# A change to a kernel

A Trainium2 kernel in Tile for eight cores. Each change is traced through the code before it is run; then its result is given, and at the end why.

## The inputs

From the reference program:

~~~python
kernel_name = 'mk_flamingo_gated_d1_seqx_r4_e72141'
~~~

The reference program's inputs, by name, type and shape, before any split over the cores:

~~~text
x: bfloat16 [8, 512, 256]
ctx_512: bfloat16 [8, 1601, 128]
g_xattn: bfloat16 [1]
g_ffn: bfloat16 [1]
L0_xattn_Wk: bfloat16 [256, 256]
L0_xattn_bk: bfloat16 [256]
L0_xattn_Wq: bfloat16 [256, 256]
L0_xattn_bq: bfloat16 [256]
L0_xattn_Wv: bfloat16 [256, 256]
L0_xattn_bv: bfloat16 [256]
L0_xattn_Wck: bfloat16 [128, 256]
L0_xattn_bck: bfloat16 [256]
L0_xattn_Wcq: bfloat16 [256, 256]
L0_xattn_bcq: bfloat16 [256]
L0_xattn_Wcv: bfloat16 [128, 256]
L0_xattn_bcv: bfloat16 [256]
L0_xattn_Wp: bfloat16 [256, 256]
L0_xattn_bp: bfloat16 [256]
L0_ffn_router_W: bfloat16 [2, 256, 6]
L0_ffn_router_b: bfloat16 [2, 6]
L0_ffn_gate_bias: bfloat16 [2, 6]
L0_ffn_exp_Wup: bfloat16 [6, 256, 256]
L0_ffn_exp_bup: bfloat16 [6, 256]
L0_ffn_exp_Wg: bfloat16 [6, 256, 256]
L0_ffn_exp_bg: bfloat16 [6, 256]
L0_ffn_exp_Wdown: bfloat16 [6, 256, 256]
L0_ffn_exp_bdown: bfloat16 [6, 256]
L0_ffn_share_Wup: bfloat16 [256, 512]
L0_ffn_share_bup: bfloat16 [512]
L0_ffn_share_Wg: bfloat16 [256, 256]
L0_ffn_share_bg: bfloat16 [256]
L0_ffn_share_Wdown: bfloat16 [256, 256]
L0_ffn_share_bdown: bfloat16 [256]
L0_ffn_norm_w: bfloat16 [2, 256]
~~~

## The kernel

This version passes the check below.

~~~python
import concourse.bass as bass
from concourse import mybir
BF = mybir.dt.bfloat16
F32 = mybir.dt.float32
I32 = mybir.dt.int32
H16 = mybir.dt.float16
F32R = mybir.dt.float32r
AF = mybir.ActivationFunctionType
OP = mybir.AluOpType
AX = mybir.AxisListType
PSUM = bass.MemoryType.PSUM
T = 512
NK = 1601
NKT = 13
SAFE2 = (60.0 / 0.25) ** 2
H = 16
E = 6
def input_shard_spec():
    b = ("core_a", "core_b", "hbm")
    return {"x": (b, None, None), "ctx_512": (b, None, None)}
def kernel(tc, ins, outs):
    nc = tc.nc
    out = outs[0]
    ctxs = []
    def pool(**kw):
        c = tc.tile_pool(**kw)
        p = c.__enter__()
        ctxs.append(c)
        return p
    cst = pool(name="cst", bufs=1)
    wrk = pool(name="wrk", bufs=2)
    pp = pool(name="pp", bufs=5)
    ps_s = pool(name="ps_s", bufs=2, space=PSUM)
    ps_a = pool(name="ps_a", bufs=1, space=PSUM)
    ps_m = pool(name="ps_m", bufs=2, space=PSUM)
    def mm_tile(shape, dt=F32):
        return ps_m.tile(shape, dt, name="mm", tag="mm")
    ident = cst.tile([128, 128], BF, name="ident")
    nc.gpsimd.memset(ident[:], 0.0)
    nc.gpsimd.affine_select(out=ident[:], in_=ident[:], compare_op=OP.not_equal, fill=1.0, base=0,
                            pattern=[[-1, 128]], channel_multiplier=1)
    rows1 = cst.tile([8, 128], BF, name="rows1")
    ctx_sb = cst.tile([128, NKT, 128], BF, name="ctx_sb")
    nc.vector.memset(ctx_sb[:, 12, :], 0.0)
    identh = cst.tile([128, 128], H16, name="identh")
    nc.gpsimd.memset(identh[:], 0.0)
    nc.gpsimd.affine_select(out=identh[:], in_=identh[:], compare_op=OP.not_equal, fill=1.0, base=0,
                            pattern=[[-1, 128]], channel_multiplier=1)
    ones_r = cst.tile([1, 128], H16, name="ones_r")
    nc.vector.memset(ones_r[:], 1.0)
    zrow = cst.tile([1, 512], BF, name="zrow")
    nc.vector.memset(zrow[:], 0.0)
    blk = cst.tile([128, 8], F32, name="blk")
    nc.vector.tensor_reduce(blk[:], ident[:].rearrange("p (a b) -> p a b", b=16), op=OP.add, axis=AX.X)
    blkw = cst.tile([128, 216], BF, name="blkw")
    nc.gpsimd.memset(blkw[:], 0.0)
    ones32 = cst.tile([32, 128], BF, name="ones32")
    nc.vector.memset(ones32[:], 1.0)
    ysB = cst.tile([128, 2, 256], H16, name="ysB")
    x_sb = cst.tile([128, 4, 256], BF, name="x_sb")
    xv = ins["x"][0, :, :].rearrange("(t p) c -> p t c", p=128)
    nc.sync.dma_start(out=x_sb[:, 0:2, :], in_=xv[:, 0:2, :])
    cv = ins["ctx_512"][0, :, :]
    def load_w(name, rows=256, cols=256, eng=None):
        t = cst.tile([128, rows // 128, cols], BF, name="w_" + name)
        (eng or nc.sync).dma_start(out=t[:], in_=ins[name][:, :].rearrange("(c p) n -> p c n", p=128))
        return t
    cvt = cv[0:1536, :].rearrange("(t p) c -> p t c", p=128)
    nc.sync.dma_start(out=ctx_sb[:, 0:4, :], in_=cvt[:, 0:4, :])
    wck = load_w("L0_xattn_Wck", rows=128, eng=nc.scalar)
    wcq = load_w("L0_xattn_Wcq", eng=nc.scalar)
    for i, n in enumerate(("bq", "bcq", "bk", "bck")):
        nc.scalar.dma_start(out=rows1[2 * i:2 * i + 2, :], in_=ins["L0_xattn_" + n][:].rearrange("(g p) -> g p", g=2))
    wcv = load_w("L0_xattn_Wcv", rows=128)
    for t in range(4, 12, 4):
        nc.sync.dma_start(out=ctx_sb[:, t:t + 4, :], in_=cvt[:, t:t + 4, :])
    nc.sync.dma_start(out=ctx_sb[0:65, 12, :], in_=cv[1536:1601, :])
    wq = load_w("L0_xattn_Wq")
    wk = load_w("L0_xattn_Wk")
    wv = load_w("L0_xattn_Wv")
    nc.sync.dma_start(out=x_sb[:, 2:4, :], in_=xv[:, 2:4, :])
    wp = load_w("L0_xattn_Wp")
    rows2 = cst.tile([34, 128], BF, name="rows2")
    ld = nc.sync.dma_start
    ld(out=rows2[0:12, :], in_=ins["L0_ffn_exp_bup"][:, :].rearrange("e (c p) -> (e c) p", p=128))
    ld(out=rows2[12:24, :], in_=ins["L0_ffn_exp_bg"][:, :].rearrange("e (c p) -> (e c) p", p=128))
    ld(out=rows2[24:28, :], in_=ins["L0_ffn_share_bup"][:].rearrange("(c p) -> c p", p=128))
    ld(out=rows2[28:30, :], in_=ins["L0_ffn_share_bg"][:].rearrange("(c p) -> c p", p=128))
    ld(out=rows2[30:32, :], in_=ins["L0_xattn_bv"][:].rearrange("(c p) -> c p", p=128))
    ld(out=rows2[32:34, :], in_=ins["L0_xattn_bcv"][:].rearrange("(c p) -> c p", p=128))
    bprow = cst.tile([1, 256], BF, name="bprow")
    ld(out=bprow[:], in_=ins["L0_xattn_bp"][:].unsqueeze(0))
    bdn = cst.tile([8, 256], BF, name="bdn")
    ld(out=bdn[0:6, :], in_=ins["L0_ffn_exp_bdown"][:, :])
    ld(out=bdn[6:7, :], in_=ins["L0_ffn_share_bdown"][:].unsqueeze(0))
    ld(out=bdn[7:8, :], in_=ins["L0_ffn_share_bdown"][:].unsqueeze(0))
    gts = cst.tile([128, 2], BF, name="gts")
    ld(out=gts[:, 0:1], in_=ins["g_xattn"][:].partition_broadcast(128))
    ld(out=gts[:, 1:2], in_=ins["g_ffn"][:].partition_broadcast(128))
    rbb = cst.tile([128, 2, 2, 6], BF, name="rbb")
    ld(out=rbb[:, :, 0, :], in_=ins["L0_ffn_router_b"][:, :].partition_broadcast(128))
    ld(out=rbb[:, :, 1, :], in_=ins["L0_ffn_gate_bias"][:, :].partition_broadcast(128))
    nwb = cst.tile([128, 2, 256], BF, name="nwb")
    ld(out=nwb[:], in_=ins["L0_ffn_norm_w"][:, :].partition_broadcast(128))
    rw = cst.tile([128, 2, 2, 6], BF, name="rw")
    ld(out=rw[:], in_=ins["L0_ffn_router_W"][:, :, :].rearrange("j (c p) e -> p j c e", p=128))
    pt = mm_tile([128, 16], BF)
    nc.tensor.transpose(pt[:, 0:8], rows1[:], ident[0:8, 0:8])
    bqk = cst.tile([128, 8], F32, name="bqk")
    nc.vector.tensor_copy(bqk[:], pt[:, 0:8])
    def rsqrt(dst, src, n, tag):
        hb = wrk.tile([128, n], F32, name="rs_h", tag="rs_h" + tag)
        nc.vector.tensor_scalar(hb[:], src, -0.5, None, op0=OP.mult)
        i = wrk.tile([128, n], I32, name="rs_i", tag="rs_i" + tag)
        nc.vector.tensor_scalar(i[:], src.bitcast(I32), 1, None, op0=OP.logical_shift_right)
        nc.vector.tensor_scalar(i[:], i[:], -1.0, float(0x5F3759DF), op0=OP.mult, op1=OP.add)
        y = i[:].bitcast(F32)
        for it in range(2):
            t = wrk.tile([128, n], F32, name="rs_t", tag="rs_t" + tag)
            nc.vector.tensor_tensor(t[:], y, y, op=OP.mult)
            nc.vector.tensor_tensor(t[:], t[:], hb[:], op=OP.mult)
            o = dst if it == 1 else wrk.tile([128, n], F32, name="rs_y", tag="rs_y" + tag)[:]
            nc.vector.scalar_tensor_tensor(o, t[:], 1.5, y, op0=OP.add, op1=OP.mult)
            y = o
    def layernorm(dsts, srcs, tag):
        n = len(srcs)
        mv = wrk.tile([128, n, 2], F32, name="ln_mv", tag="ln_mv" + tag)
        for i in range(n):
            st = wrk.tile([128, 6], F32, name="ln_st", tag="ln_st")
            nc.vector.bn_stats(st[:], srcs[i])
            nc.vector.bn_aggr(mv[:, i, :], st[:])
        ve = wrk.tile([128, n], F32, name="ln_ve", tag="ln_ve" + tag)
        nc.vector.tensor_scalar(ve[:], mv[:, :, 1], 1e-5, None, op0=OP.add)
        r = wrk.tile([128, n], F32, name="ln_r", tag="ln_r" + tag)
        rsqrt(r[:], ve[:], n, tag)
        for i in range(n):
            nc.vector.tensor_scalar(dsts[i], srcs[i], mv[:, i, 0:1], r[:, i:i + 1], op0=OP.subtract, op1=OP.mult)
    xn = cst.tile([128, 4, 256], H16, name="xn")
    xnT = cst.tile([128, 2, T], H16, name="xnT")
    def ln_half(ch, eng):
        ts = range(2 * ch, 2 * ch + 2)
        layernorm([xn[:, t, :] for t in ts], [x_sb[:, t, :] for t in ts], "a")
        ptx = mm_tile([128, 2, 256], H16)
        for c in range(2):
            for u, t in enumerate(ts):
                nc.tensor.transpose(ptx[:, c, 128 * u:128 * u + 128], xn[:, t, 128 * c:128 * c + 128], identh[:])
        eng(xnT[:, :, 256 * ch:256 * ch + 256], ptx[:])
    ctxT = cst.tile([128, NKT * 128], BF, name="ctxT")
    def ctx_t(q, eng):
        n = 4 if q < 3 else 1
        ptx = mm_tile([128, 512], BF)
        for t in range(n):
            nc.tensor.transpose(ptx[:, 128 * t:128 * t + 128], ctx_sb[:, 4 * q + t, :], ident[:])
        eng(ctxT[:, 512 * q:512 * q + 128 * n], ptx[:, 0:128 * n])
    ctx_t(0, nc.scalar.copy)
    ln_half(0, nc.vector.tensor_copy)
    identf = cst.tile([128, 128], F32, name="identf")
    nc.gpsimd.tensor_copy(identf[:], identh[:])
    nc.gpsimd.tensor_copy(blkw[:, 104:112], blk[:])
    nc.gpsimd.memset(ysB[:], 0.0)
    def vec_bias(dst, src, col):
        nc.vector.tensor_scalar(dst, src, bqk[:, col:col + 1], None, op0=OP.add)
    def act_bias(dst, src, col):
        nc.scalar.activation(dst, src, AF.Identity, bias=bqk[:, col:col + 1])
    qz = {k: [cst.tile([128, 2, 8, 256], H16, name=f"qz{k}{G}") for G in range(2)] for k in "sc"}
    kT = {"s": [cst.tile([128, T], H16, name=f"kT{G}") for G in range(2)],
          "c": [cst.tile([128, NKT * 128], H16, name=f"ckT{G}") for G in range(2)]}
    for G in range(2):
        nc.gpsimd.memset(kT["c"][G][:, NK:], 0.0)
    vS = cst.tile([128, 4, H, 17], H16, name="vS")
    vC = cst.tile([128, NKT, H, 17], H16, name="vC")
    nc.gpsimd.memset(vS[:, :, :, 16], 1.0)
    nc.gpsimd.memset(vC[:, :, :, 16], 1.0)
    qraw = {k: [cst.tile([128, T], H16, name=f"q{k}{G}") for G in range(2)] for k in "sc"}
    def proj_x(w, G, ch, bi, dst, evac=None):
        p = mm_tile([128, 256])
        for c in range(2):
            nc.tensor.matmul(p[:], w[:, c, 128 * G:128 * G + 128], xnT[:, c, 256 * ch:256 * ch + 256],
                             start=(c == 0), stop=(c == 1))
        (evac or vec_bias)(dst[:, 256 * ch:256 * ch + 256], p[:], bi + G)
    def proj_q(kind, G, ch, evac=None):
        w, bi = (wq, 0) if kind == "s" else (wcq, 2)
        proj_x(w, G, ch, bi, qraw[kind][G], evac)
    def mask_q(kind, G, ch, heads):
        for h in heads:
            nc.vector.tensor_scalar(qz[kind][G][:, ch, h, :], qraw[kind][G][:, 256 * ch:256 * ch + 256],
                                    blk[:, h:h + 1], None, op0=OP.mult)
    def proj_k(G, ch, evac=None):
        proj_x(wk, G, ch, 4, kT["s"][G], evac)
    def proj_ck(G, q, evac=None):
        n = 512 if q < 3 else NK - 1536
        p = mm_tile([128, 512])
        nc.tensor.matmul(p[:, 0:n], wck[:, 0, 128 * G:128 * G + 128], ctxT[:, 512 * q:512 * q + n], start=True, stop=True)
        (evac or vec_bias)(kT["c"][G][:, 512 * q:512 * q + n], p[:, 0:n], 6 + G)
    def proj_vs(ch):
        t = 2 * ch
        p = mm_tile([128, 2, 256])
        for u in range(2):
            for c in range(2):
                nc.tensor.matmul(p[:, u, :], xnT[:, c, 128 * (t + u):128 * (t + u) + 128], wv[:, c, :],
                                 start=(c == 0), stop=(c == 1))
        nc.vector.tensor_copy(vS[:, t:t + 2, :, 0:16], p[:].rearrange("p t (h d) -> p t h d", d=16))
    def proj_vc(t):
        m = min(2, NKT - t)
        p = mm_tile([128, 2, 256])
        for u in range(m):
            nc.tensor.matmul(p[:, u, :], ctxT[:, 128 * (t + u):128 * (t + u) + 128], wcv[:, 0, :], start=True, stop=True)
        nc.vector.tensor_copy(vC[:, t:t + m, :, 0:16], p[:, 0:m, :].rearrange("p t (h d) -> p t h d", d=16))
    def need_scores(kind, kt):
        if kind == "c" and kt % 4 == 0:
            if kt == 0:
                proj_q("c", 0, 0, act_bias)
                mask_q("c", 0, 0, range(4))
                proj_ck(0, 0, act_bias)
                ctx_t(1, nc.vector.tensor_copy)
            else:
                if kt < 12:
                    ctx_t(kt // 4 + 1, nc.vector.tensor_copy)
                proj_ck(0, kt // 4)
        elif kind == "s" and kt == 0:
            proj_q("s", 0, 0)
            mask_q("s", 0, 0, range(4))
            proj_k(0, 0)
    def need_pv(kind, kt):
        if kind == "c" and kt % 2 == 0:
            proj_vc(kt)
        elif kind == "s" and kt == 0:
            proj_vs(0)
    flag_i = cst.tile([1, 1], I32, name="flag_i")
    flag_m = cst.tile([128, 1], I32, name="flag_m")
    flag_v = []
    def phase_a_fill():
        yield
        yield
        weight_loads()
        mask_q("c", 0, 0, range(4, 8))
        yield
        proj_q("c", 1, 0)
        mask_q("c", 1, 0, range(4))
        yield
        proj_ck(1, 0)
        yield
        mask_q("c", 1, 0, range(4, 8))
        yield
        for q in range(1, 4):
            proj_ck(1, q)
            yield
        proj_q("s", 1, 0)
        mask_q("s", 1, 0, range(4))
        yield
        proj_k(1, 0)
        mask_q("s", 1, 0, range(4, 8))
        yield
        ln_half(1, nc.vector.tensor_copy)
        yield
        mask_q("s", 0, 0, range(4, 8))
        yield
        for kind in "cs":
            for G in range(2):
                proj_q(kind, G, 1)
                yield
        for G in range(2):
            proj_k(G, 1)
            yield
        proj_vs(1)
        yield
        pieces = [qraw["s"][0][:], qraw["s"][1][:], qraw["c"][0][:], qraw["c"][1][:], kT["s"][0][:], kT["s"][1][:]]
        for q in range(4):
            n = 512 if q < 3 else NK - 1536
            for G in range(2):
                pieces.append(kT["c"][G][:, 512 * q:512 * q + n])
        npc = len(pieces)
        pn = ps_a.tile([8 * npc, 512], F32, name="pn", tag="z")
        sqs = {}
        masks = [(k, G, hs) for k in "cs" for G in range(2) for hs in (range(4), range(4, 8))]
        for i in range(npc + 2):
            if i < npc:
                sq = wrk.tile([128, 512], BF, name="sq", tag="sq", bufs=3)
                n = pieces[i].shape[-1]
                nc.gpsimd.tensor_tensor(sq[:, 0:n], pieces[i], pieces[i], op=OP.mult)
                sqs[i] = (sq, n)
            if i < len(masks):
                mask_q(masks[i][0], masks[i][1], 1, masks[i][2])
            if i >= 2:
                sq, n = sqs.pop(i - 2)
                o = 8 * (i - 2)
                nc.tensor.matmul(pn[:, 0:n], blkw[:, 104 - o:104 - o + 8 * npc], sq[:, 0:n], start=(i == 2),
                                 stop=(i == npc + 1), skip_group_check=True)
            yield
        nm = wrk.tile([8 * npc, 1], F32, name="nm", tag="nm", bufs=1)
        nc.vector.tensor_reduce(nm[:], pn[:], op=OP.max, axis=AX.X)
        p = mm_tile([1, 8 * npc])
        nc.tensor.matmul(p[:], nm[:], identf[0:8 * npc, 0:8 * npc], start=True, stop=True)
        yield
        row = wrk.tile([1, 14, 8], F32, name="nrow", tag="nrow", bufs=1)
        nc.vector.tensor_copy(row[:, 0:npc, :].rearrange("p a b -> p (a b)"), p[:])
        for i in (8, 10, 12):
            nc.vector.tensor_tensor(row[:, 6:8, :], row[:, 6:8, :], row[:, i:i + 2, :], op=OP.max)
        nc.vector.tensor_tensor(row[:, 0:4, :], row[:, 0:4, :], row[:, 4:8, :], op=OP.mult)
        f1 = wrk.tile([1, 2], BF, name="f1", tag="f1", bufs=1)
        f2 = wrk.tile([1, 1], F32, name="f2", tag="f2", bufs=1)
        nc.vector.tensor_reduce(f2[:], row[:, 0:4, :], op=OP.max, axis=AX.XY)
        nc.vector.tensor_scalar(f2[:], f2[:], SAFE2, None, op0=OP.is_le)
        nc.vector.tensor_scalar(f1[:, 0:1], f2[:], -1.0, 1.0, op0=OP.mult, op1=OP.add)
        nc.vector.tensor_copy(flag_i[:], f1[:, 0:1])
        p = mm_tile([128, 1])
        nc.tensor.matmul(p[:], ones32[0:1, :], f1[:, 0:1], start=True, stop=True)
        nc.vector.tensor_copy(flag_m[:], p[:])
        yield
    bff = cst.tile([128, 34], F32, name="bff")
    bfh = cst.tile([128, 34], F32, name="bfh")
    brow = cst.tile([1, 256], H16, name="brow")
    tg = cst.tile([128, 2], F32, name="tg")
    rwf = cst.tile([128, 2, 2, 6], F32, name="rwf")
    def ffn_prep():
        pt = mm_tile([128, 64], BF)
        nc.tensor.transpose(pt[:, 0:34], rows2[:], ident[0:34, 0:34])
        nc.vector.tensor_copy(bff[:], pt[:, 0:34])
        nc.vector.tensor_scalar(bfh[:], bff[:], 0.5, None, op0=OP.mult)
        yield
        bvs = cst.tile([128, 2], H16, name="bvs")
        nc.vector.tensor_tensor(bvs[:], bff[:, 30:32], bff[:, 32:34], op=OP.add)
        pb = mm_tile([1, 256])
        for c in range(2):
            nc.tensor.matmul(pb[:], bvs[:, c:c + 1], wp[:, c, :], start=(c == 0), stop=(c == 1))
        nc.vector.tensor_tensor(brow[:], pb[:], bprow[:], op=OP.add)
        yield
        nc.scalar.activation(tg[:], gts[:], AF.Tanh)
        nc.gpsimd.tensor_copy(rwf[:], rw[:])
        yield
    def tile_r(name, cols=256):
        return cst.tile([128, 2, cols], F32R, name="w_" + name)
    def load_r(t, name):
        nc.gpsimd.tensor_copy(t[0:1, 0, 0:1], kT["c"][0][0:1, 512:513])
        nc.gpsimd.dma_start(out=t[:], in_=ins[name][:, :].rearrange("(c p) n -> p c n", p=128))
    swup = tile_r("swup", 512)
    swg = tile_r("swg")
    swd = tile_r("swd")
    swdh = tile_r("swdh")
    ew = {}
    for n in ("Wup", "Wg", "Wdown"):
        ew[n] = [cst.tile([128, 2, 256], F32R, name=f"e{n}{e}") for e in range(E)]
    sel = cst.tile([8, 8, 128], H16, name="sel")
    def weight_loads():
        load_r(swup, "L0_ffn_share_Wup")
        load_r(swg, "L0_ffn_share_Wg")
        load_r(swd, "L0_ffn_share_Wdown")
        nc.gpsimd.tensor_scalar(swdh[:], swd[:].bitcast(F32), 0.5, None, op0=OP.mult)
        for e in range(E):
            for n in ("Wup", "Wg", "Wdown"):
                t = ew[n][e]
                nc.gpsimd.tensor_copy(t[0:1, 0, 0:1], kT["c"][0][0:1, 512:513])
                nc.gpsimd.dma_start(out=t[:], in_=ins["L0_ffn_exp_" + n][e, :, :].rearrange("(c p) n -> p c n", p=128))
        nc.gpsimd.memset(sel[:], 0.0)
        nc.gpsimd.affine_select(out=sel[:], in_=sel[:], compare_op=OP.not_equal, fill=1.0, base=0,
                                pattern=[[-1, 8], [0, 128]], channel_multiplier=1)
    every = cst.tile([128, 1, 8, 512], BF, name="every")
    def attention(ch, y, mT=None, first=False):
        q0, W, nt = 256 * ch, 256, 2
        blocks = [("c", kt, q0, W) for kt in range(NKT)]
        for kt in range((q0 + W) // 128):
            qs = max(q0, kt * 128)
            blocks.append(("s", kt, qs, q0 + W - qs))
        items = [(g, *b) for g in range(4) for b in blocks]
        scs, accs = {}, {}
        def scores(i):
            g, kind, kt, qs, w = items[i]
            if first and g == 0:
                need_scores(kind, kt)
            G, hb = g // 2, 4 * (g % 2)
            sc = ps_s.tile([128, 4, 256], F32, name="sc", tag="sc")
            kk = kT[kind][G][:, 128 * kt:128 * kt + 128]
            qq = qz[kind][G][:, ch, :, qs - q0:qs - q0 + w]
            if mT is None:
                for j in range(0, 4, 2):
                    nc.tensor.matmul(sc[:, j:j + 2, 0:w], kk, qq[:, hb + j:hb + j + 2, :], start=True, stop=True)
            else:
                for j in range(4):
                    r = 16 * (kind == "c") + 4 * g + j
                    mrow = wrk.tile([32, 256], BF, name="mrow", tag="mrow")
                    nc.vector.tensor_scalar(mrow[:, 0:w], mT[:, qs:qs + w], identf[0:32, r:r + 1], None, op0=OP.mult)
                    nc.tensor.matmul(sc[:, j, 0:w], kk, qq[:, hb + j, :], start=True, stop=False)
                    nc.tensor.matmul(sc[:, j, 0:w], ones32[:], mrow[:, 0:w], start=False, stop=True)
            scs[i] = sc
        def exps(i):
            g, kind, kt, qs, w = items[i]
            sc = scs.pop(i)
            p = pp.tile([128, 4, 256], BF, name="p", tag="p")
            nc.scalar.activation(p[:, :, 0:w], sc[:, :, 0:w], AF.Exp, scale=0.25)
            if kind == "s" and kt * 128 >= q0:
                nc.gpsimd.affine_select(out=p[:, :, 0:128], in_=p[:, :, 0:128],
                                        pattern=[[0, 4], [1, 128]], base=0, channel_multiplier=-1,
                                        compare_op=OP.is_ge, fill=0.0)
            return p
        def pv(i, p):
            g, kind, kt, qs, w = items[i]
            if first and g == 0:
                need_pv(kind, kt)
            if i % len(blocks) == 0:
                acc = ps_a.tile([128, nt, 2, 4, 17], F32, name="acc", tag="acc")
                ncol = nt * 2 * 4 * 17
                nc.tensor.matmul(acc[:].rearrange("p a b c d -> p (a b c d)"), zrow[:, 0:128], zrow[:, 0:ncol],
                                 start=True, stop=False, skip_group_check=True)
                accs[g] = acc
            acc = accs[g]
            rows = 65 if (kind == "c" and kt == 12) else 128
            v = vS if kind == "s" else vC
            for j in range(4):
                for u in range(w // 128):
                    qt = (qs - q0) // 128 + u
                    nc.tensor.matmul(acc[:, qt, 0 if kind == "s" else 1, j, :],
                                     p[0:rows, j, 128 * u:128 * u + 128],
                                     v[0:rows, kt, 4 * g + j, :],
                                     start=False, stop=False, skip_group_check=True)
            if i % len(blocks) == len(blocks) - 1:
                rc = wrk.tile([128, nt * 8], F32, name="rc", tag="rc")
                af = acc[:].rearrange("p a b c d -> p (a b c) d")
                nc.vector.reciprocal(rc[:], af[:, :, 16])
                ym = wrk.tile([128, nt, 2, 64], F32, name="ym", tag="ym")
                nc.vector.tensor_tensor(ym[:].rearrange("p a b (c d) -> p (a b c) d", d=16), af[:, :, 0:16],
                                        rc[:].unsqueeze(2).to_broadcast([128, nt * 8, 16]), op=OP.mult)
                nc.gpsimd.tensor_tensor(y[:, :, 64 * g:64 * g + 64], ym[:, :, 0, :], ym[:, :, 1, :], op=OP.add)
        scores(0)
        scores(1)
        for i in range(len(items)):
            p = exps(i)
            if i + 2 < len(items):
                scores(i + 2)
            pv(i, p)
            yield
    def row_max():
        mT = cst.tile([32, T], BF, name="mT")
        for qt in range(4):
            m = wrk.tile([128, 32], F32, name="mx", tag="mx", bufs=1)
            for h in range(16):
                G = h // 8
                lq = {k: qz[k][G][:, qt // 2, h % 8, 128 * (qt % 2):128 * (qt % 2) + 128] for k in "sc"}
                n = 128 * qt + 128
                sc = ps_s.tile([128, 4, 256], F32, name="sc", tag="sc")
                s1 = sc[:].rearrange("p a b -> p (a b)")
                nc.tensor.matmul(s1[:, 0:n], lq["s"], kT["s"][G][:, 0:n], start=True, stop=True)
                st = wrk.tile([128, 512], F32, name="mst", tag="yz", bufs=1)
                nc.vector.tensor_copy(st[:, 0:n], s1[:, 0:n])
                nc.gpsimd.affine_select(out=st[:, n - 128:n], in_=st[:, n - 128:n], pattern=[[-1, 128]], base=0,
                                        channel_multiplier=1, compare_op=OP.is_ge, fill=-3.0e38)
                nc.vector.tensor_reduce(m[:, h:h + 1], st[:, 0:n], op=OP.max, axis=AX.X)
                mc = wrk.tile([128, 4], F32, name="mxc", tag="mxc")
                for q in range(4):
                    nq = 512 if q < 3 else NK - 1536
                    if q % 2 == 0:
                        sc = ps_s.tile([128, 4, 256], F32, name="sc", tag="sc")
                        s1 = sc[:].rearrange("p a b -> p (a b)")
                    o = 512 * (q % 2)
                    nc.tensor.matmul(s1[:, o:o + nq], lq["c"], kT["c"][G][:, 512 * q:512 * q + nq], start=True, stop=True)
                    nc.vector.tensor_reduce(mc[:, q:q + 1], s1[:, o:o + nq], op=OP.max, axis=AX.X)
                nc.vector.tensor_reduce(m[:, 16 + h:17 + h], mc[:], op=OP.max, axis=AX.X)
            mb = wrk.tile([128, 32], BF, name="mxb", tag="mxb", bufs=1)
            nc.vector.tensor_scalar(mb[:], m[:], -1.0, None, op0=OP.mult)
            pm = mm_tile([32, 128], BF)
            nc.tensor.transpose(pm[:], mb[:], ident[:])
            nc.vector.tensor_copy(mT[:, 128 * qt:128 * qt + 128], pm[:])
        return mT
    def attn_post(q0, y, res):
        W, nt = 256, 2
        yT = wrk.tile([128, 2, W], H16, name="yT", tag="yT")
        pty = mm_tile([128, 2, W], H16)
        for u in range(nt):
            for c in range(2):
                nc.tensor.transpose(pty[:, c, 128 * u:128 * u + 128], y[:, u, 128 * c:128 * c + 128], identh[:])
        nc.vector.tensor_copy(yT[:], pty[:])
        x1 = wrk.tile([128, nt, 256], F32, name="x1", tag="x1")
        for u in range(nt):
            po = mm_tile([128, 256])
            for c in range(2):
                nc.tensor.matmul(po[:], yT[:, c, 128 * u:128 * u + 128], wp[:, c, :], start=(c == 0), stop=False)
            nc.tensor.matmul(po[:], ones_r[:], brow[:], start=False, stop=True)
            nc.vector.scalar_tensor_tensor(x1[:, u, :], po[:], tg[:, 0:1], x_sb[:, q0 // 128 + u, :],
                                           op0=OP.mult, op1=OP.add)
        xf = wrk.tile([128, nt, 256], F32, name="xf", tag="xf")
        layernorm([xf[:, u, :] for u in range(nt)], [x1[:, u, :] for u in range(nt)], "b")
        res.append((x1, xf))
    def to_T(xf, W):
        nt = W // 128
        xfT = wrk.tile([128, 2, W], F32, name="xfT", tag="xfT", bufs=1)
        xfR = wrk.tile([128, 2, W], F32R, name="xfR", tag="xfR", bufs=1)
        ptx = mm_tile([128, 2, W])
        for u in range(nt):
            for c in range(2):
                nc.tensor.transpose(ptx[:, c, 128 * u:128 * u + 128], xf[:, u, 128 * c:128 * c + 128], identf[:])
        nc.vector.tensor_copy(xfR[:], ptx[:])
        nc.scalar.copy(xfT[:], ptx[:])
        return xfT, xfR
    def ffn(x1, xf, q0, W, ob, tail):
        nt = W // 128
        for j in range(2):
            xfT, xfR = to_T(xf, W)
            pg = mm_tile([128, nt, 8])
            for u in range(nt):
                for c in range(2):
                    nc.tensor.matmul(pg[:, u, 0:6], xfT[:, c, 128 * u:128 * u + 128], rwf[:, j, c, :],
                                     start=(c == 0), stop=(c == 1))
            yield
            gb = wrk.tile([128, nt, 2, 8], F32, name="gb", tag="gb")
            nc.vector.memset(gb[:, :, :, 6:8], -1e30)
            nc.vector.tensor_tensor(gb[:, :, 0, 0:6], pg[:, :, 0:6],
                                    rbb[:, j, 0, :].unsqueeze(1).to_broadcast([128, nt, 6]), op=OP.add)
            nc.vector.tensor_tensor(gb[:, :, 1, 0:6], gb[:, :, 0, 0:6],
                                    rbb[:, j, 1, :].unsqueeze(1).to_broadcast([128, nt, 6]), op=OP.add)
            m8 = wrk.tile([128, nt, 8], F32, name="m8", tag="m8")
            selw = wrk.tile([128, nt, 6], F32, name="selw", tag="selw")
            gm = wrk.tile([128, nt, 6], F32, name="gm", tag="gm")
            sm = wrk.tile([128, nt], F32, name="sm", tag="sm")
            wb = wrk.tile([128, nt, 8], H16, name="wb", tag="wb")
            for u in range(nt):
                nc.vector.max(m8[:, u, :], gb[:, u, 1, :])
                nc.vector.tensor_scalar(selw[:, u, :], gb[:, u, 1, 0:6], m8[:, u, 1:2], 0.5, op0=OP.is_ge, op1=OP.mult)
            nc.vector.tensor_tensor(gm[:], selw[:], gb[:, :, 0, 0:6], op=OP.mult)
            nc.vector.tensor_reduce(sm[:], gm[:], op=OP.add, axis=AX.X)
            nc.vector.tensor_tensor(gm[:], gb[:, :, 0, 0:6], sm[:].unsqueeze(2).to_broadcast([128, nt, 6]), op=OP.subtract)
            nc.scalar.activation(gm[:], gm[:], AF.Tanh)
            nc.vector.scalar_tensor_tensor(wb[:, :, 0:6], gm[:], 1.0, selw[:], op0=OP.add, op1=OP.mult)
            nc.vector.memset(wb[:, :, 6:8], 1.0)
            ptw = mm_tile([8, W], H16)
            for u in range(nt):
                nc.tensor.transpose(ptw[:, 128 * u:128 * u + 128], wb[:, u, :], identh[:])
            wT = wrk.tile([8, W], H16, name="wT", tag="wT")
            nc.vector.tensor_copy(wT[:], ptw[:])
            yield
            wB = wrk.tile([128, E, W], F32, name="wB", tag="wB", bufs=1)
            for e in range(0, E, 2):
                pw = mm_tile([128, 2, W])
                for u in range(2):
                    nc.tensor.matmul(pw[:, u, :], sel[:, e + u, :], wT[:], start=True, stop=True)
                if tail:
                    nc.scalar.copy(wB[:, e:e + 2, :], pw[:])
                else:
                    nc.vector.tensor_scalar(wB[:, e:e + 2, :], pw[:], 0.5, None, op0=OP.mult)
            yield
            z = ps_a.tile([128, nt, 256], F32, name="z", tag="z")
            nc.tensor.matmul(z[:].rearrange("p a b -> p (a b)"), zrow[:, 0:128], zrow[:, 0:nt * 256],
                             start=True, stop=False, skip_group_check=True)
            for u in range(nt):
                nc.tensor.matmul(z[:, u, :], wT[:, 128 * u:128 * u + 128], bdn[:], start=False, stop=False,
                                 skip_group_check=True)
            def wsel(e):
                if e < E:
                    return (lambda hc, ic: ew["Wup"][e][:, hc, 128 * ic:128 * ic + 128],
                            lambda ic, jc: ew["Wg"][e][:, ic, 128 * jc:128 * jc + 128],
                            lambda ic: ew["Wdown"][e][:, ic, :], 2 * e, 12 + 2 * e)
                q = e - E
                return (lambda hc, ic: swup[:, hc, 256 * q + 128 * ic:256 * q + 128 * ic + 128],
                        lambda ic, jc: swg[:, ic, 128 * jc:128 * jc + 128],
                        lambda ic: (swd if tail else swdh)[:, ic, :], 24 + 2 * q, 28)
            def stage_up(e):
                up, gw, dn, bu, bg = wsel(e)
                if tail:
                    sct = ps_s.tile([128, 4, 256], F32, name="sc", tag="sc")
                    ph = sct[:, 0:2, :]
                    pgt = sct[:, 2:4, :]
                else:
                    ph = mm_tile([128, 2, W])[:]
                    pgt = None
                for ic in range(2):
                    for hc in range(2):
                        nc.tensor.matmul(ph[:, ic, :], up(hc, ic), xfR[:, hc, :], start=(hc == 0), stop=(hc == 1))
                hb = wrk.tile([128, 2, W], F32R, name="hb", tag="hb", bufs=3)
                for ic in range(2):
                    nc.vector.tensor_scalar(hb[:, ic, :], ph[:, ic, :], bff[:, bu + ic:bu + ic + 1], None, op0=OP.add)
                hw = None
                if tail and e < E:
                    hw = wrk.tile([128, 2, W], F32, name="gh", tag="gh", bufs=2)
                    nc.gpsimd.tensor_tensor(hw[:], hb[:].bitcast(F32), wB[:, e, :].unsqueeze(1).to_broadcast([128, 2, W]),
                                            op=OP.mult)
                return hb, pgt, hw
            def stage_gate(e, hb, pgt, hw):
                up, gw, dn, bu, bg = wsel(e)
                if pgt is None:
                    pgt = mm_tile([128, 2, W])[:]
                for jc in range(2):
                    for ic in range(2):
                        nc.tensor.matmul(pgt[:, jc, :], gw(ic, jc), hb[:, ic, :], start=(ic == 0), stop=(ic == 1))
                sg = wrk.tile([128, 2, W], F32, name="sg", tag="sg", bufs=2)
                av = wrk.tile([128, 2, W], F32R, name="av", tag="av", bufs=3)
                wbe = wB[:, e, :].unsqueeze(1).to_broadcast([128, 2, W]) if e < E else None
                if tail:
                    for jc in range(2):
                        nc.scalar.activation(sg[:, jc, :], pgt[:, jc, :], AF.Silu, bias=bff[:, bg + jc:bg + jc + 1])
                    nc.vector.tensor_tensor(av[:], sg[:], hw[:] if e < E else hb[:].bitcast(F32), op=OP.mult)
                else:
                    gh = wrk.tile([128, 2, W], F32, name="gh", tag="gh", bufs=2)
                    for jc in range(2):
                        nc.scalar.activation(sg[:, jc, :], pgt[:, jc, :], AF.Tanh, bias=bfh[:, bg + jc:bg + jc + 1], scale=0.5)
                        nc.vector.scalar_tensor_tensor(gh[:, jc, :], pgt[:, jc, :], bff[:, bg + jc:bg + jc + 1],
                                                       hb[:, jc, :].bitcast(F32), op0=OP.add, op1=OP.mult)
                    if e < E:
                        nc.gpsimd.tensor_tensor(gh[:], gh[:], wbe, op=OP.mult)
                    nc.vector.scalar_tensor_tensor(av[:], sg[:], 1.0, gh[:], op0=OP.add, op1=OP.mult)
                return av
            def stage_down(e, av):
                up, gw, dn, bu, bg = wsel(e)
                for u in range(nt):
                    for ic in range(2):
                        nc.tensor.matmul(z[:, u, :], av[:, ic, 128 * u:128 * u + 128], dn(ic), start=False,
                                         stop=False, skip_group_check=True)
            order = [6, 7, 0, 1, 2, 3, 4, 5]
            hbs, avs = {}, {}
            for i in range(len(order) + 2):
                if i < 8:
                    hbs[i] = stage_up(order[i])
                    yield
                if 1 <= i < 9:
                    avs[i - 1] = stage_gate(order[i - 1], *hbs.pop(i - 1))
                    yield
                if i >= 2:
                    stage_down(order[i - 2], avs.pop(i - 2))
                    yield
            yz = wrk.tile([128, nt, 256], F32, name="yz", tag="yz", bufs=1)
            nc.vector.tensor_tensor(yz[:], z[:], xf[:], op=OP.add)
            mv = wrk.tile([128, nt, 2], F32, name="rm_mv", tag="rm_mv")
            for u in range(nt):
                st = wrk.tile([128, 6], F32, name="rm_st", tag="rm_st")
                nc.vector.bn_stats(st[:], yz[:, u, :])
                nc.vector.bn_aggr(mv[:, u, :], st[:])
            ms = wrk.tile([128, nt], F32, name="ms", tag="ms")
            nc.vector.tensor_tensor(ms[:], mv[:, :, 0], mv[:, :, 0], op=OP.mult)
            nc.vector.scalar_tensor_tensor(ms[:], ms[:], 1e-6, mv[:, :, 1], op0=OP.add, op1=OP.add)
            r = wrk.tile([128, nt], F32, name="rm_r", tag="rm_r")
            rsqrt(r[:], ms[:], nt, "c")
            xf = wrk.tile([128, nt, 256], F32, name="xf2", tag=f"xf2{j}", bufs=1)
            for u in range(nt):
                nc.vector.scalar_tensor_tensor(xf[:, u, :], yz[:, u, :], r[:, u:u + 1], nwb[:, j, :],
                                               op0=OP.mult, op1=OP.mult)
        for u in range(nt):
            nc.vector.scalar_tensor_tensor(ob[:, 256 * u:256 * u + 256], xf[:, u, :], tg[:, 1:2], x1[:, u, :],
                                           op0=OP.mult, op1=OP.add)
    def gather(ob, slot, q0, W):
        nt = W // 128
        ev = every[:, slot, :, 0:nt * 256]
        with tc.collective(replica_groups=[list(range(8))], shared_outs=[ev], sems=1) as cc:
            (recv,) = cc.sems
            cc.remote_dma_broadcast_einops(ev, ob[:], remote_sem=recv, repeat="R p f -> S p R f")
            cc.wait_inc(recv, 16, acquire=[ev])
        for b in range(8):
            nc.sync.dma_start(out=out[b, q0:q0 + W, :].rearrange("(u p) c -> p u c", p=128),
                              in_=ev[:, b, :].rearrange("p (u c) -> p u c", c=256))
    def weave(main, fill, ratio):
        credit = 0.0
        alive = True
        for _ in main:
            credit += ratio
            while alive and credit >= 1.0:
                credit -= 1.0
                try:
                    next(fill)
                except StopIteration:
                    alive = False
        if alive:
            for _ in fill:
                pass
    def chain(*gs):
        for g in gs:
            yield from g
    r = []
    y0 = cst.tile([128, 2, 256], H16, name="y0")
    y1 = cst.tile([128, 2, 256], H16, name="y1")
    weave(attention(0, y0, first=True), chain(phase_a_fill(), ffn_prep()), 0.75)
    fl = nc.values_load(flag_i[0:1, 0:1], min_val=0, max_val=1)
    tc.mark_branch_hint_location("safe")
    with tc.If(fl > 0, label="safe", preferred_fallthrough_block=False):
        mT = row_max()
        for _ in attention(0, y0, mT):
            pass
        for _ in attention(1, ysB, mT):
            pass
    attn_post(0, y0, r)
    obs = [cst.tile([128, 512], BF, name=f"ob{i}") for i in range(2)]
    weave(attention(1, y1), ffn(r[0][0], r[0][1], 0, 256, obs[0], False), 0.85)
    gather(obs[0], 0, 0, 256)
    nc.vector.copy_predicated(y1[:], flag_m[:].unsqueeze(2).to_broadcast([128, 2, 256]), ysB[:])
    attn_post(256, y1, r)
    for _ in ffn(r[1][0], r[1][1], 256, 256, obs[1], True):
        pass
    gather(obs[1], 0, 256, 256)
    for c in reversed(ctxs):
        c.__exit__(None, None, None)
~~~

## The check

Each version is built for the chip and then run in the instruction-level simulator with its race detector on. The run must end, and the outputs must be finite and agree with the reference within bounds. A version can fail by a data race, a semaphore race, a deadlock, NaN or inf, wrong values, a read of memory that it has not written, or a refusal by the build. The simulator fills memory that was never written with NaN and refuses most reads of bytes that still belong to an earlier tile. Tile gives a tile its slot at its first write; tiles of one tag take their slots in the order in which the code first writes them, while other ready work may be reordered; a deadlock over slots is found when the kernel is built.

## Change 1, to the kernel above

~~~diff
--- before.py
+++ after.py
@@ -230,9 +230,6 @@
     flag_m = cst.tile([128, 1], I32, name="flag_m")
     flag_v = []
     def phase_a_fill():
-        yield
-        yield
-        weight_loads()
         mask_q("c", 0, 0, range(4, 8))
         yield
         proj_q("c", 1, 0)
@@ -307,6 +304,8 @@
         nc.tensor.matmul(p[:], ones32[0:1, :], f1[:, 0:1], start=True, stop=True)
         nc.vector.tensor_copy(flag_m[:], p[:])
         yield
+        flag_v.append(nc.values_load(flag_i[0:1, 0:1], min_val=0, max_val=1))
+        yield
     bff = cst.tile([128, 34], F32, name="bff")
     bfh = cst.tile([128, 34], F32, name="bfh")
     brow = cst.tile([1, 256], H16, name="brow")
@@ -330,9 +329,10 @@
         yield
     def tile_r(name, cols=256):
         return cst.tile([128, 2, cols], F32R, name="w_" + name)
-    def load_r(t, name):
-        nc.gpsimd.tensor_copy(t[0:1, 0, 0:1], kT["c"][0][0:1, 512:513])
-        nc.gpsimd.dma_start(out=t[:], in_=ins[name][:, :].rearrange("(c p) n -> p c n", p=128))
+    def load_r(t, name, e=None):
+        src = ins[name][:, :] if e is None else ins[name][e, :, :]
+        nc.gpsimd.tensor_copy(t[0:1, 0, 0:1], kT["c"][0][0:1, 0:1])
+        nc.gpsimd.dma_start(out=t[:], in_=src.rearrange("(c p) n -> p c n", p=128))
     swup = tile_r("swup", 512)
     swg = tile_r("swg")
     swd = tile_r("swd")
@@ -343,17 +343,21 @@
     sel = cst.tile([8, 8, 128], H16, name="sel")
     def weight_loads():
         load_r(swup, "L0_ffn_share_Wup")
+        yield
         load_r(swg, "L0_ffn_share_Wg")
+        yield
         load_r(swd, "L0_ffn_share_Wdown")
-        nc.gpsimd.tensor_scalar(swdh[:], swd[:].bitcast(F32), 0.5, None, op0=OP.mult)
+        yield
         for e in range(E):
             for n in ("Wup", "Wg", "Wdown"):
-                t = ew[n][e]
-                nc.gpsimd.tensor_copy(t[0:1, 0, 0:1], kT["c"][0][0:1, 512:513])
-                nc.gpsimd.dma_start(out=t[:], in_=ins["L0_ffn_exp_" + n][e, :, :].rearrange("(c p) n -> p c n", p=128))
-        nc.gpsimd.memset(sel[:], 0.0)
-        nc.gpsimd.affine_select(out=sel[:], in_=sel[:], compare_op=OP.not_equal, fill=1.0, base=0,
-                                pattern=[[-1, 8], [0, 128]], channel_multiplier=1)
+                load_r(ew[n][e], "L0_ffn_exp_" + n, e)
+                yield
+            if e == 0:
+                nc.gpsimd.tensor_scalar(swdh[:], swd[:].bitcast(F32), 0.5, None, op0=OP.mult)
+                nc.gpsimd.memset(sel[:], 0.0)
+                nc.gpsimd.affine_select(out=sel[:], in_=sel[:], compare_op=OP.not_equal, fill=1.0, base=0,
+                                        pattern=[[-1, 8], [0, 128]], channel_multiplier=1)
+                yield
     every = cst.tile([128, 1, 8, 512], BF, name="every")
     def attention(ch, y, mT=None, first=False):
         q0, W, nt = 256 * ch, 256, 2
@@ -643,28 +647,37 @@
         for b in range(8):
             nc.sync.dma_start(out=out[b, q0:q0 + W, :].rearrange("(u p) c -> p u c", p=128),
                               in_=ev[:, b, :].rearrange("p (u c) -> p u c", c=256))
-    def weave(main, fill, ratio):
-        credit = 0.0
-        alive = True
+    def weave(main, *fills):
+        fills = [[g, ratio, -ratio * start] for g, ratio, start in fills]
         for _ in main:
-            credit += ratio
-            while alive and credit >= 1.0:
-                credit -= 1.0
-                try:
-                    next(fill)
-                except StopIteration:
-                    alive = False
-        if alive:
-            for _ in fill:
-                pass
+            for f in fills:
+                if f[0] is None:
+                    continue
+                f[2] += f[1]
+                while f[2] >= 1.0 and f[0] is not None:
+                    f[2] -= 1.0
+                    try:
+                        next(f[0])
+                    except StopIteration:
+                        f[0] = None
+        for f in fills:
+            if f[0] is not None:
+                for _ in f[0]:
+                    pass
     def chain(*gs):
         for g in gs:
             yield from g
     r = []
     y0 = cst.tile([128, 2, 256], H16, name="y0")
     y1 = cst.tile([128, 2, 256], H16, name="y1")
-    weave(attention(0, y0, first=True), chain(phase_a_fill(), ffn_prep()), 0.75)
-    fl = nc.values_load(flag_i[0:1, 0:1], min_val=0, max_val=1)
+    def post_ffn():
+        attn_post(0, y0, r)
+        yield
+        yield from ffn(r[0][0], r[0][1], 0, 256, obs[0], False)
+    PE, POOL = mybir.EngineType.PE, mybir.EngineType.Pool
+    with tc.manual_schedule(engines={PE, POOL}):
+        weave(attention(0, y0, first=True), (ffn_prep(), 0.2, 8), (phase_a_fill(), 1.0, 3), (weight_loads(), 0.5, 3))
+    fl = flag_v[0]
     tc.mark_branch_hint_location("safe")
     with tc.If(fl > 0, label="safe", preferred_fallthrough_block=False):
         mT = row_max()
@@ -672,9 +685,9 @@
             pass
         for _ in attention(1, ysB, mT):
             pass
-    attn_post(0, y0, r)
     obs = [cst.tile([128, 512], BF, name=f"ob{i}") for i in range(2)]
-    weave(attention(1, y1), ffn(r[0][0], r[0][1], 0, 256, obs[0], False), 0.85)
+    with tc.manual_schedule(engines={PE}):
+        weave(attention(1, y1), (post_ffn(), 0.85, 0))
     gather(obs[0], 0, 0, 256)
     nc.vector.copy_predicated(y1[:], flag_m[:].unsqueeze(2).to_broadcast([128, 2, 256]), ysB[:])
     attn_post(256, y1, r)
~~~

### Trace

1. Hunks in order.
 - `phase_a_fill`: loses two leading yields and the call to `weight_loads()`.
 - End of `phase_a_fill`: gains `flag_v.append(nc.values_load(flag_i[0:1, 0:1], ...))`.
 - `load_r`: takes an expert index and reads `kT["c"][0][0:1, 0:1]` instead of column 512.
 - `weight_loads`: becomes a generator; the `swdh` scaling and the `sel` fill move after expert 0.
 - `weave`: takes several fills, each with a ratio and a start.
 - `attn_post(0, y0, r)`: moves into `post_ffn`, woven with `attention(1, y1)`.
 - Both weaves: run under `tc.manual_schedule`, the first fixing PE and Pool, the second PE.
 - No pool, tag, shape or `bufs` changes.

2. Weave arithmetic. The first main has 4 × (13 + 2) = 60 items. `phase_a_fill` starts at credit -3 and gains 1 per item, so its step k is emitted after `pv(i)` with i = k + 2: step 1 at i=3. `weight_loads` starts at -1.5 and gains 0.5, so its first load comes after five items. `ffn_prep` starts at -1.6 and gains 0.2, so it begins near item 13 or 14, depending on rounding. `weight_loads` has 3 + 18 + 1 = 22 yields and fits in 28. The final loop drains any fill still alive, so all fills finish before the `If`.

3. Does a fill step now read something emitted later? The first 34 `phase_a_fill` steps are: 1 mask c00 heads 4-7; 2 `proj_q("c",1,0)`; 3 `proj_ck(1,0)`; 4 mask; 5-7 `proj_ck(1,1..3)`; 8 `proj_q("s",1,0)`; 9 `proj_k(1,0)`; 10 `ln_half(1)`; 11 mask s00 heads 4-7; 12-15 `proj_q(kind, G, 1)`; 16-17 `proj_k(G, 1)`; 18 `proj_vs(1)`; 19-34 the pieces.
 - Step 1 reads `qraw["c"][0]`, written in `scores(0)`.
 - Step 6 (i=8) needs `ctxT` block 2, made by `ctx_t(2)` in `scores(4)`, emitted at i=2.
 - Step 7 (i=9) needs block 3, made in `scores(8)`, emitted at i=6.
 - Step 11 is the close one. It reads `qraw["s"][0]`, written by `need_scores("s", 0)` in `scores(13)`, emitted at i=11. Step 11 falls at i=13, two items later.
 - The pieces, from i=21, read all of `kT["c"][0]`; its last block comes from `scores(12)`, emitted at i=10. Steps 12 to 17 supply the second halves of `qraw` and `kT["s"]`.
 Every source precedes its read.

4. Does the main read something a fill emits too late? Group 1 begins with `scores(15)`, emitted at i=13, and needs c00 heads 4-7 (step 1, i=3). Its first "s" block is item 28, emitted at i=26, and needs step 11 (i=13). Group 2 begins with `scores(30)`, emitted at i=28, and needs `qz["c"][1]` and `kT["c"][1]`, complete by step 7 (i=9). Its "s" operands come from steps 8 and 9. For `attention(1)`, the eight `masks` entries go out in the first eight piece trips, and `proj_vs(1)` fills `vS[:, 2:4]`. All of them precede the second weave.

5. Weight loads. `kT["c"][0][0:1, 0:1]` is written by `proj_ck(0, 0, act_bias)` in `scores(0)`, before the first fill step, so the copy reads written bytes. The source is fp16 in SBUF and the target is the same F32R element as before, which GpSimd can reach. For experts, `ins[name][e, :, :]` with name `"L0_ffn_exp_" + n` gives the same two-dimensional source as the removed lines. The DMA casts from GpSimd, and the Trainium skill's DMA page ties casting to that queue. The seeded element overlaps the DMA destination, a tracked write after write. `swdh` is computed after `swd` is loaded, three expert loads later, and is first read in `ffn` with `tail` False, in the second weave. `sel` likewise.

6. Can the fixed PE and Pool orders deadlock? The emitted order is itself a valid schedule if every reused slot's old tile has all its accessors emitted earlier.
 - `sc`, two slots: `scores(i + 2)` replaces tile i, and `exps(i)` is emitted just before.
 - `p`, five slots: `pv(i)` consumes tile i in the same trip.
 - `acc`, one slot: at i=15 it replaces group 0's tile, whose reciprocal and multiply are emitted at i=14.
 - `mm`, two slots: each projection, transpose or `ctx_t` emits its evacuation before its generator yields, so no tile stays open across another fill. `ffn_prep` likewise copies `pt` and `pb` before yielding.
 - `sq`, three slots: trip 3 replaces `sq` 0, whose matmul is emitted in trip 2. On the last trips, 14 and 15, only matmuls remain.
 - `z` tag, one slot: `pn` is reduced into `nm` before `ffn` writes `z`.
 No slot or data wait points to a later instruction, so no cycle forms.

7. Pool order in particular. The causal `affine_select` on `p`, the `sq` multiplies, the weight copies, `swdh` and the `y` adds share one in-order engine. The `swdh` operation may hold Pool until the `swd` DMA lands, but that DMA was issued earlier on the same queue and waits on nothing behind it. This costs time only. The Trainium skill's GPSIMD page warns that consecutive Pool instructions do not order the cores against each other. Here `memset` then `affine_select` on `sel` works in place on the same partitions, and the tracked dependency also covers it.

8. Second weave. `post_ffn` refers to `obs`, assigned before the generator runs. It calls `attn_post(0, y0, r)`, which appends to `r` before `r[0][0]` is read. The fallback's `attention(0, y0, mT)` is inside the `If`, emitted before, so `y0` is final. `brow` and `tg` come from `ffn_prep`, already drained.
 Slots: `hb` has three; `stage_up(3)` replaces tile 0, read by gate 0 two trips earlier. `av` has three, and down 0 is emitted in trip 2. The one `z` slot of j=1 follows the `yz` read of j=0. The `ph` and `pgt` tiles are evacuated within their own stage before a yield. PE in code order therefore has no wait pointing forward. The fill needs 1 + 2 × 27 = 55 yields against 68 × 0.85 = 57, and the drain covers any rest. `gather(obs[0], ...)` follows.

9. The early `values_load`. `flag_i` is written by `nc.vector.tensor_copy(flag_i[:], f1[:, 0:1])` in the preceding step, before the load, and nothing writes it again. On PE and Pool the load sits at step 37, near i=39, and waits for the VectorE chain behind the norm matmuls, all emitted earlier, so it cannot block its own producer. `flag_v[0]` exists because the generator is run to its end. How the builder keeps a register live across the rest of the block is not in the printed lines; the value is used once, in `fl > 0`, and no later printed line reloads it.

10. PSUM in the changed interleave. `pn` uses `start=(i == 2)` once and accumulates after; `acc` has its own tag and `zrow` start. Bank total: `ps_s` 2 × 2, `ps_a` 1 + 1, `ps_m` 2, making 8. Two open groups never share a bank, so the new interleave clears nobody's written-bits.

11. Weighing. The riskiest new access is step 11's read of `qraw["s"][0]`, closed by `scores(13)` at i=11 ahead of the step at i=13. After it come the fixed PE and Pool orders, closed by every reused tile having its readers emitted first. What stays open is how the builder treats `values_load` inside the manual block. The forecast is a pass.

Verdict before the run: it passes the check (chance of passing: 82 in 100).

### Result

The version passed the check.

## Why change 1 passed

A near version read memory that it had not written, or went out of bounds:

~~~text
concourse.bass_interp.WorkerFailure: Worker process crashed during simulation: 1 (exit code 1), 2 (exit code 1), 3 (exit code 1), 4 (exit code 1), 5 (exit code 1), 6 (exit code 1), 7 (exit code 1), 8 (exit code 1)
Worker 1 raised RuntimeError: Attempt to read data for sbuf tensor qs0_247 (id: 56) accessed memory that's uninitialized
(The other workers' errors are in this exception's `raised`, and on stderr.)
~~~

From that version to this one:

~~~diff
--- before.py
+++ after.py
@@ -677,5 +677,5 @@
     PE, POOL = mybir.EngineType.PE, mybir.EngineType.Pool
     with tc.manual_schedule(engines={PE, POOL}):
-        weave(attention(0, y0, first=True), (ffn_prep(), 0.2, 8), (phase_a_fill(), 1.0, 0), (weight_loads(), 0.5, 3))
+        weave(attention(0, y0, first=True), (ffn_prep(), 0.2, 8), (phase_a_fill(), 1.0, 3), (weight_loads(), 0.5, 3))
     fl = flag_v[0]
     tc.mark_branch_hint_location("safe")
~~~

The place most easily broken is step 11 of `phase_a_fill`, `mask_q("s", 0, 0, range(4, 8))`, which reads the first half of `qraw["s"][0]`. Its writer is not in that fill: it is `proj_q("s", 0, 0)` in `need_scores("s", 0)`, reached in `scores(13)`. Since `attention` emits `scores(i + 2)` in trip i, that write is emitted at i=11.

With `(phase_a_fill(), 1.0, 3)` the credit starts at -3, so step k runs after trip i = k + 2 and step 11 after i=13, behind the write. The near version has `(phase_a_fill(), 1.0, 0)`: step k runs after i = k - 1, so step 11 runs after i=10, one trip before the write. Its message names `qs0_247`, and the code names that buffer `f"q{k}{G}"` with k "s" and G 0. The message does not name the reader, but by the same count step 11 is the only read of that buffer emitted ahead of its write.

The rule comes from the code and the message: a fill step must be emitted after the main-loop trip that writes what it reads. Tile keeps conflicting accesses to a buffer in the order in which the code emits them, so it cannot move a write ahead of a read emitted earlier. The start of 3 holds the order here.

On a chip. No chip run of this version is shown, and a pass in the simulator leaves that open.

The trace in hindsight. The forecast was right. Step 3 decided it, with step 2's arithmetic: `scores(13)` at i=11, step 11 at i=13; the near version's failure is on that buffer.

Step 6 is false in "each projection, transpose or `ctx_t` emits its evacuation before its generator yields, so no tile stays open across another fill". In `phase_a_fill` the tile `p = mm_tile([1, 8 * npc])` is written at step 35 (i=37) and copied to `row` after the yield, at step 36 (i=38). No `mm` tile is written between: `ffn_prep` has finished and group 0 is past. Two slots suffice.

The pass shows that `values_load` inside the manual block builds and runs. It does not by itself settle step 9's doubt about the register, since a wrong nonzero value would only run the fallback, which computes the same attention.

To carry over. When a woven generator's start or ratio changes, compute for each fill step the main-loop trip after which it is emitted, and compare it with the trip that writes each buffer the step reads.
